# A change to a kernel

A Trainium2 kernel in raw Bass. Each change is traced through the code before it is run; then its result is given, and at the end why.

## The inputs

From the reference program:

~~~python
kernel_name = 'mk_vit_tower_d1_tok_img1024_r4_2f1231'
~~~

The reference program's inputs, by name, type and shape:

~~~text
x: float32 [16, 3, 96, 96]
L0_tok_W: float32 [256, 768]
L0_tok_b: float32 [256]
L0_tok_cls_token: float32 [1, 1, 256]
L0_tok_pos_embedding: float32 [1, 37, 256]
L0_attn_Wq: float32 [256, 1024]
L0_attn_Wk: float32 [256, 512]
L0_attn_Wv: float32 [256, 512]
L0_attn_Wo: float32 [1024, 256]
L0_ffn_shared_up: float32 [2, 128, 256]
L0_ffn_shared_down: float32 [2, 256, 128]
L0_ffn_routed_up: float32 [16, 128, 256]
L0_ffn_routed_down: float32 [16, 256, 128]
L0_ffn_router_w: float32 [16, 256]
~~~

## The kernel

This version passes the check below. Parts that the changes do not touch are left out, as marked.

~~~python
from contextlib import ExitStack
import concourse.bass as bass
from concourse import mybir
F32 = mybir.dt.float32
F32R = mybir.dt.float32r
BF16 = mybir.dt.bfloat16
ALU = mybir.AluOpType
ACT = mybir.ActivationFunctionType
AX_X = mybir.AxisListType.X
P = 128
IMAGES, PATCHES, TOKENS = 16, 36, 37
HALVES = 2
HT = IMAGES // HALVES * TOKENS
T = IMAGES * TOKENS
GROUPS = (3, 3, 2)
NG = HALVES * len(GROUPS)
GN = [g * TOKENS for g in GROUPS] * HALVES
G0 = [sum(GN[:g]) for g in range(NG)]
GMAX = max(GN)
TILES = -(-T // P)
TN = [min(P, T - i * P) for i in range(TILES)]
HID = 256
KH = HID // P
KP = 3 * 16 * 16 // P
# ... lines 25 to 30 stand in the diff
EXPW = KH * P + HID
SPLIT_RING = 4
WARM_UPS = 6
# ... lines 34 to 36 left out
MASKED = -1.0e30
EPS = 1e-5
QKV = (NH + 2 * NKV) * D
CHUNK = 512
# ... lines 41 to 45 left out
SCALE = float(D) ** -0.5
def build(nc, xT, wpT, aux_w, aux_sel, w_qkv, w_o, w_ffn, w_r, cos_t, sin_t, ident_in, mask_in, out):
    outer = ExitStack()
    with outer:
        def sb(name, shape, dt=F32, scope=outer):
# ... lines 51 to 66 stand in the diff
        wo_lo = sb("wo_lo", [P, NH, HID], F32R)
        wr_sb = sb("wr_sb", [P, KH, NROUTED])
        h = sb("h", [P, TILES, HID])
        hn = sb("hn", [P, 2, HID])
        hnT = sb("hnT", [P, KH, T])
        hnT_hi = sb("hnT_hi", [P, KH, T], F32R)
        hnT_lo = sb("hnT_lo", [P, KH, T], F32R)
        v_sb = sb("v_sb", [P, NG, NKV * D])
        stats = sb("stats", [P, 2 * TILES, 6])
        mv = sb("mv", [P, 2 * TILES, 2])
        vare = sb("vare", [P, 2 * TILES])
        lnv = sb("lnv", [P, 2 * TILES])
# ... lines 79 to 85 stand in the diff
        rsum = sb("rsum", [P, TILES])
        rinv = sb("rinv", [P, TILES])
        rlog = sb("rlog", [P, TILES, NROUTED])
        rexp = sb("rexp", [P, TILES, NROUTED + PADS])
        rrest = sb("rrest", [P, TILES, NROUTED + PADS])
        rtop = sb("rtop", [P, TILES, 8])
        gate = sb("gate", [P, TILES, NROUTED])
# ... lines 93 to 98 stand in the diff
        heads_lo = sb("heads_lo", [P, NH, T], F32R, late)
        att = ExitStack()
        wqkv_sb = sb("wqkv_sb", [P, KH, QKV], F32, att)
# ... lines 102 to 108 stand in the diff
        probs = sb("probs", [GMAX, 2, NH, GMAX], F32, att)
        probsT = sb("probsT", [GMAX, 2, NH, GMAX], F32, att)
        att.close()
# ... lines 112 to 115 left out
        act = sb("act", [P, ACT_RING, SPAN], F32, ffn)
        act_hi = sb("act_hi", [P, ACT_RING, SPAN], F32R, ffn)
# ... lines 118 to 124 stand in the diff
        l_aux = sem("l_aux")
        l_const = sem("l_const")
        l_qkv = [sem(f"l_qkv{c}") for c in range(QKV // CHUNK)]
# ... lines 128 to 130 left out
        l_ffn = [sem(f"l_ffn{n}") for n in range(6)]
        s_out = sem("s_out")
# ... lines 133 to 139 stand in the diff
        wo_lo_made = sem("wo_lo_made")
        zeros_made = sem("zeros_made")
        tok_made = sem("tok_made")
        h_kept = sem("h_kept")
# ... lines 144 to 155 left out
        qk_made = sem("qk_made")
        qk_swapped = sem("qk_swapped")
        qk_cos = sem("qk_cos")
        qk_sin = sem("qk_sin")
        qk_roped = sem("qk_roped")
# ... lines 161 to 170 stand in the diff
        pT_kept = sem("pT_kept")
        pv_made = sem("pv_made")
        pv_hi_kept = sem("pv_hi_kept")
        pv_lo_kept = sem("pv_lo_kept")
# ... lines 175 to 195 left out
        y_made = sem("y_made")
        y_added = sem("y_added")
# ... lines 198 to 204 stand in the diff
            else:
                a = KP * P * i + k * TN[i]
            return slice(a, a + TN[i])
        def load_chunk(queue, what, k):
            if what == "wp":
                queue.dma_start(wp_sb[:, k, :], wpT[:, k, :]).then_inc(l_wp[k], 16)
            else:
# ... lines 212 to 226 stand in the diff
            return slice(G0[g], G0[g] + GN[g])
        def half(b):
            return slice(b * HT, (b + 1) * HT)
        def tiles_with(t):
            return -(-t // P)
        def groups_with(t):
            return sum(G0[g] < t for g in range(NG))
        def quad(buf, g, c):
            return buf[0:GN[g], g % 2, QUAD * c:QUAD * c + QUAD, 0:GN[g]]
        def quad_bank(n, g, rows=None):
            return bank[n][0:rows or GN[g], 0:QUAD * GN[g]].rearrange("p (h t) -> p h t", h=QUAD)
        def per_head(buf, g, c):
            return buf[0:GN[g], g, QUAD * c:QUAD * c + QUAD].unsqueeze(2).broadcast_to([GN[g], QUAD, GN[g]])
# ... lines 240 to 260 left out
        def _(sp):
            def load_projection(c):
                cs = slice(c * CHUNK, (c + 1) * CHUNK)
                sp.dma_start(wqkv_sb[:, :, cs], w_qkv[:, c, :, :]).then_inc(l_qkv[c], 16)
            for k in range(KP):
                load_chunk(sp, ("wp", "x")[k % 2], k)
            sp.dma_start(auxs_sb[:], aux_sel).then_inc(l_aux, 16)
            sp.dma_start(ident[:], ident_in).then_inc(l_const, 16)
            load_projection(QKV_ORDER[0])
            sp.dma_start(mask_f[:], mask_in).then_inc(l_const, 16)
            load_projection(QKV_ORDER[1])
            sp.dma_start(cos_sb[:], cos_t).then_inc(l_rope, 16)
            sp.dma_start(sin_sb[:], sin_t).then_inc(l_rope, 16)
            for c in QKV_ORDER[2:]:
# ... lines 275 to 281 stand in the diff
            for n, (a, z) in enumerate(OUT_STORES):
                sp.wait_ge(y_added, ND - NP + n + 1)
                rows = TN[z - 1]
                sp.dma_start(out[a * P:(z - 1) * P + rows, :].rearrange("(i p) c -> p i c", p=rows),
                             h[0:rows, a:z, :]).then_inc(s_out, 16)
            sp.wait_ge(s_out, 16 * len(OUT_STORES))
        @block.gpsimd
        def _(pool):
            def qkv_low(n):
                c = QKV_ORDER[n]
                cs = slice(c * CHUNK, (c + 1) * CHUNK)
                pool.wait_ge(qkv_hi_made, n + 1)
                nc.gpsimd.tensor_tensor(wqkv_lo[:, :, cs], wqkv_sb[:, :, cs], wqkv_hi[:, :, cs].bitcast(F32),
                                        ALU.subtract).then_inc(qkv_lo_made, 1)
            def sine(n):
# ... lines 297 to 304 stand in the diff
                nc.gpsimd.tensor_tensor(quad(probs, g, c), quad(probs, g, c), per_head(sinv, g, c),
                                        ALU.mult).then_inc(sc_norm, 1)
            def low_parts(e):
                pool.wait_ge(l_ffn[e // 3], 16)
                pool.wait_ge(exp_hi_made, e + 1)
                if e == 2:
                    pool.wait_ge(sc_made, 2 * NG)
                nc.gpsimd.tensor_tensor(exp_lo[:, e % SPLIT_RING, :], ffn_sb[:, e, :],
                                        exp_hi[:, e % SPLIT_RING, :].bitcast(F32),
# ... lines 314 to 332 stand in the diff
            for n in range(0, 3):
                low_parts(n)
            normalise(4, 0)
            normalise(4, 1)
            low_parts(3)
            normalise(5, 0)
            normalise(5, 1)
            for n in range(4, 18):
                low_parts(n)
        @block.scalar
        def _(act_e):
            for k in range(KP):
                load_chunk(act_e, ("x", "wp")[k % 2], k)
            act_e.dma_start(aux_sb[:], aux_w).then_inc(l_aux, 16)
            for i in range(EARLY, TILES):
                late_x = slice(KP * P * i, KP * (P * i + TN[i]))
                act_e.dma_start(x_sb[:, late_x], xT[:, late_x]).then_inc(l_later_x[i - EARLY], 16)
            def qkv_high(n):
                c = QKV_ORDER[n]
                cs = slice(c * CHUNK, (c + 1) * CHUNK)
                act_e.wait_ge(l_qkv[c], 16)
                nc.scalar.activation(wqkv_hi[:, :, cs], wqkv_sb[:, :, cs], ACT.Copy).then_inc(qkv_hi_made, 1)
            def keep_tokens(i):
                act_e.wait_ge(hn_made, i + 1)
                nc.scalar.activation(h[0:TN[i], i, :], token_bank(i)[0:TN[i], 0:HID], ACT.Copy).then_inc(h_kept, 1)
            def inv_std(n):
                r = slice(0, TN[n % TILES])
                act_e.wait_ge(vare_made, n + 1)
                nc.scalar.activation(lnv[r, n:n + 1], vare[r, n:n + 1], ACT.Ln, scale=-2.0).then_inc(ln_made, 1)
                act_e.wait_ge(ln_made, n + 1)
                nc.scalar.activation(y0[r, n:n + 1], lnv[r, n:n + 1], ACT.Exp, scale=-0.5).then_inc(y0_made, 1)
            def turned_high(n):
# ... lines 365 to 371 stand in the diff
            def keep_turned(n):
                i = n % TILES
                act_e.wait_ge(lo_made, n + 1)
                src = turned_bank(n)[:, 0:KH * TN[i]].rearrange("p (k t) -> p k t", k=KH)
                nc.scalar.activation(hnT[:, :, tile(i)], src, ACT.Copy).then_inc(hnT_kept, 1)
            def wo_high():
                act_e.wait_ge(l_wo, 16)
                nc.scalar.activation(wo_hi[:], wo_sb[:], ACT.Copy).then_inc(wo_hi_made, 1)
            def swap(n):
# ... lines 381 to 400 stand in the diff
                                     ACT.Copy).then_inc(pv_hi_kept, 1)
            def high_parts(e):
                act_e.wait_ge(l_ffn[e // 3], 16)
                if e >= SPLIT_RING:
                    act_e.wait_ge(y_made, drain(e - SPLIT_RING, NP - 1) + 1)
                nc.scalar.activation(exp_hi[:, e % SPLIT_RING, :], ffn_sb[:, e, :], ACT.Copy).then_inc(exp_hi_made, 1)
            def gelu(u):
                e, b = UNITS[u]
                r, n = u % ACT_RING, SPANS[b][1] - SPANS[b][0]
                act_e.wait_ge(up_made, u + 1)
                if u >= ACT_RING:
                    act_e.wait_ge(act_lo_made, u - ACT_RING + 1)
                nc.scalar.activation(act[:, r, 0:n], bank[up_bank(u)][:, 0:n], ACT.Gelu).then_inc(act_made, 1)
                if u >= ACT_RING:
                    act_e.wait_ge(y_made, drained_by(u - ACT_RING))
                nc.scalar.activation(act_hi[:, r, 0:n], bank[up_bank(u)][:, 0:n], ACT.Gelu).then_inc(act_hi_made, 1)
            def router_exp():
                act_e.wait_ge(r_less, 1)
                nc.scalar.activation(rexp[:, :, 0:NROUTED], rlog[:], ACT.Exp).then_inc(r_exp, 1)
# ... lines 420 to 426 left out
            inv_std(2)
# ... lines 428 to 430 left out
            turned_high(2)
            keep_tokens(1)
# ... lines 433 to 480 stand in the diff
            high_parts(0)
            exps(3, 0)
            keep_pT(2, 0)
            exps(3, 1)
            exps(4, 0)
            for n in range(1, 4):
                high_parts(n)
            heads_high(2, 0)
            keep_pT(2, 1)
            keep_pT(3, 0)
            exps(4, 1)
            heads_high(2, 1)
            inv_std(5)
            keep_pT(3, 1)
            exps(5, 0)
            heads_high(3, 0)
            heads_high(3, 1)
            exps(5, 1)
            turned_high(5)
            keep_turned(5)
            inv_std(6)
            keep_pT(4, 0)
            keep_pT(4, 1)
            inv_std(7)
            heads_high(4, 0)
            heads_high(4, 1)
            keep_pT(5, 0)
            turned_high(6)
            keep_pT(5, 1)
            turned_high(7)
            keep_turned(6)
            keep_turned(7)
            heads_high(5, 0)
            heads_high(5, 1)
            inv_std(8)
            turned_high(8)
            inv_std(9)
            gelu(0)
            turned_high(9)
# ... lines 520 to 524 left out
            high_parts(4)
# ... lines 526 to 554 left out
        def _(dve):
# ... lines 556 to 571 left out
            def norm_apply(n):
# ... lines 573 to 576 left out
                nc.vector.tensor_scalar(vyy[r, one], y0[r, one], y0[r, one], vare[r, one],
                                        ALU.mult, ALU.mult).then_inc(vyy_made, 1)
                dve.wait_ge(vyy_made, n + 1)
                nc.vector.tensor_scalar(rstd[r, one], vyy[r, one], 1.5, y0[r, one],
                                        ALU.add, ALU.mult).then_inc(rstd_made, 1)
# ... lines 582 to 584 left out
                nc.vector.tensor_scalar(hn[r, n % 2, :], normed(n), mv[r, n, 0:1], rstd[r, one],
                                        ALU.subtract, ALU.mult).then_inc(hn_made, 1)
            def turned_low(n):
                i = n % TILES
                dve.wait_ge(hi_made, n + 1)
                src = turned_bank(n)[:, 0:KH * TN[i]].rearrange("p (k t) -> p k t", k=KH)
# ... lines 591 to 608 stand in the diff
                    if n > first:
                        rope_add(n - 1)
                rope_add(last - 1)
# ... lines 612 to 630 stand in the diff
                dve.wait_ge(pv_hi_kept, 2 * g + c + 1)
                hs = slice(QUAD * c, QUAD * c + QUAD)
                nc.vector.tensor_tensor(heads_lo[:, hs, group(g)], quad_bank(c, g, P),
                                        heads_hi[:, hs, group(g)].bitcast(F32), ALU.subtract).then_inc(pv_lo_kept, 1)
            def add_residual(i):
                dve.wait_ge(wo_made, i + 1)
                r = slice(0, TN[i])
                nc.vector.tensor_tensor(h[r, i, :], turned_bank(TILES + i)[r, 0:HID], h[r, i, :],
                                        ALU.add).then_inc(h_added, 1)
            per_expert = [P, TILES, NROUTED]
            def router_less_max():
                logits = bank[7][0:P, 0:TILES * NROUTED].rearrange("p (i r) -> p i r", i=TILES)
                dve.wait_ge(rl_made, TILES)
                nc.vector.tensor_reduce(rmax[:], logits, AX_X, ALU.max).then_inc(r_max, 1)
# ... lines 645 to 674 left out
            def add_expert(e, p):
# ... lines 676 to 683 left out
                for k, i in enumerate(PIECES[p]):
                    r = slice(0, TN[i])
                    y = y_bank(d)[r, k * HID:(k + 1) * HID]
                    if e < NSHARED:
                        last = nc.vector.tensor_tensor(h[r, i, :], y, h[r, i, :], ALU.add)
                    else:
                        one = slice(e - NSHARED, e - NSHARED + 1)
                        last = nc.vector.scalar_tensor_tensor(h[r, i, :], y, gate[r, i, one], h[r, i, :],
                                                              ALU.mult, ALU.add)
                last.then_inc(y_added, 1)
            def make_zeros():
                nc.vector.memset(zeros[:], 0.0).then_inc(zeros_made, 1)
            def split_added():
                dve.wait_ge(l_aux, 32)
                nc.vector.tensor_copy(aux_high[64:128, :], aux_sb[64:128, :]).then_inc(c_aux_high, 1)
                nc.vector.tensor_copy(aux_pick[:].rearrange("p (i t) -> p i t", t=TOKENS),
                                      auxs_sb[:].unsqueeze(1).broadcast_to([P, IMAGES, TOKENS])).then_inc(c_pick, 1)
                nc.vector.tensor_copy(aux_parts[0:64, :], aux_sb[0:64, :]).then_inc(c_aux, 1)
# ... lines 702 to 713 stand in the diff
            def zero_logits():
                dve.wait_ge(pT_kept, 2 * NG)
                nc.vector.memset(bank[7][0:P, 0:TILES * NROUTED], 0.0).then_inc(rl_zeroed, 1)
# ... lines 717 to 724 left out
            turned_low(0)
            norm_stats(3)
            norm_stats(4)
            turned_low(1)
            turned_low(2)
# ... lines 730 to 797 stand in the diff
            less_max(4, 0)
            inv_sum(2, 1)
            inv_sum(3, 0)
            inv_sum(3, 1)
            add_residual(0)
            norm_stats(5)
            less_max(4, 1)
            heads_low(2, 0)
            less_max(5, 0)
            heads_low(2, 1)
            norm_apply(5)
            less_max(5, 1)
            heads_low(3, 0)
            heads_low(3, 1)
            turned_low(5)
            inv_sum(4, 0)
            inv_sum(4, 1)
            inv_sum(5, 0)
            inv_sum(5, 1)
            add_residual(1)
            norm_stats(6)
            add_residual(2)
            norm_stats(7)
            norm_apply(6)
            norm_apply(7)
            heads_low(4, 0)
            heads_low(4, 1)
            turned_low(6)
            turned_low(7)
            heads_low(5, 0)
            heads_low(5, 1)
            zero_logits()
            add_residual(3)
            norm_stats(8)
            norm_apply(8)
            add_residual(4)
            norm_stats(9)
            norm_apply(9)
            turned_low(8)
            turned_low(9)
# ... lines 838 to 914 left out
        def _(pe):
            def three(ps, pairs, more=False):
                for n, (a_hi, a_lo, b_hi, b_lo) in enumerate(pairs):
                    for m, (a, b) in enumerate(((a_hi, b_hi), (a_hi, b_lo), (a_lo, b_hi))):
                        last = nc.tensor.matmul(ps, a, b, start=(n == 0 and m == 0),
                                                stop=(n == len(pairs) - 1 and m == 2 and not more))
                return last
# ... lines 922 to 944 left out
            def turn_norm(n):
                i = n % TILES
                if n == 0:
                    pe.wait_ge(l_const, 32)
                pe.wait_ge(hn_made, n + 1)
                if 2 <= n < TILES:
                    pe.wait_ge(lo_made, n - 1)
                for k in range(KH):
                    last = nc.tensor.transpose(turned_bank(n)[:, k * TN[i]:(k + 1) * TN[i]],
# ... lines 954 to 973 stand in the diff
                    pe.wait_ge(qkv_lo_made, 4)
                if g >= 2:
                    pe.wait_ge(v_kept, g - 1)
                else:
                    pe.wait_ge(h_kept, TILES)
                vs = slice(ROPED * D, QKV)
                three(bank[g % 2][0:GN[g], :],
# ... lines 981 to 1008 stand in the diff
            def attend(g, c):
# ... lines 1010 to 1017 stand in the diff
                        bank[c][:, 2 * j * GN[g]:2 * (j + 1) * GN[g]].rearrange("p (h t) -> p h t", h=2),
                        v_sb[0:GN[g], g, kv * D:(kv + 1) * D],
                        probsT[0:GN[g], g % 2, 2 * kv:2 * kv + 2, 0:GN[g]], start=True, stop=True)
                last.then_inc(pv_made, 1)
            def project_out(i):
# ... lines 1023 to 1029 stand in the diff
                      [(heads_hi[:, k, tile(i)], heads_lo[:, k, tile(i)], wo_hi[:, k, :], wo_lo[:, k, :])
                       for k in range(NH)]).then_inc(wo_made, 1)
            def route(i):
# ... lines 1033 to 1036 left out
                for k in range(KH):
                    last = nc.tensor.matmul(bank[7][0:TN[i], i * NROUTED:(i + 1) * NROUTED], hnT[:, k, tile(i)],
                                            wr_sb[:, k, :], start=(k == 0), stop=(k == KH - 1))
                last.then_inc(rl_made, 1)
# ... lines 1041 to 1054 left out
            def down(e, p):
# ... lines 1056 to 1066 left out
                for k, i in enumerate(PIECES[p]):
                    a = slice(i * P - SPANS[b][0], i * P - SPANS[b][0] + TN[i])
                    last = three(y_bank(d)[0:TN[i], k * HID:(k + 1) * HID],
                                 [(act_hi[:, act_slot(x, b), a], act_lo[:, act_slot(x, b), a],
                                   exp_hi[:, x % SPLIT_RING, KH * P:], exp_lo[:, x % SPLIT_RING, KH * P:]) for x in both])
                last.then_inc(y_made, 1)
# ... lines 1073 to 1078 left out
            turn_norm(0)
            tokens_added(3)
            tokens(4)
# ... lines 1082 to 1127 stand in the diff
            attend(1, 1)
            scores(3, 1)
            scores(4, 0)
            project_out(0)
            scores(4, 1)
            attend(2, 0)
            turn_probs(2, 1)
            turn_probs(3, 0)
            scores(5, 0)
            attend(2, 1)
            turn_probs(3, 1)
            attend(3, 0)
            scores(5, 1)
            attend(3, 1)
            turn_norm(5)
            project_out(1)
            project_out(2)
            turn_probs(4, 0)
            turn_probs(4, 1)
            attend(4, 0)
            attend(4, 1)
            turn_probs(5, 0)
            turn_probs(5, 1)
            turn_norm(6)
            turn_norm(7)
            attend(5, 0)
            attend(5, 1)
            project_out(3)
            project_out(4)
            route(0)
            turn_norm(8)
            for n in range(0, 4):
                up(n)
            turn_norm(9)
# ... lines 1162 to 1292 left out
~~~

## The check

Each version is built for the chip and then run in the instruction-level simulator with its race detector on. The run must end, and the outputs must be finite and agree with the reference within bounds. A version can fail by a data race, a semaphore race, a deadlock, NaN or inf, wrong values, a read of memory that it has not written, or a refusal by the build. The simulator fills memory that was never written with NaN and refuses most reads of bytes that still belong to an earlier tile.

## Change 1, to the kernel above

~~~diff
--- before.py
+++ after.py
@@ -25,6 +25,7 @@
 D = 128
 NH, NKV = 8, 4
 ROPED = NH + NKV
+PAIRS = ROPED // 2
 QUAD = 4
 NSHARED, NROUTED, TOPK = 2, 16, 4
 NEXP = NSHARED + NROUTED
@@ -51,16 +52,9 @@
             return scope.enter_context(nc.sbuf_tensor(name, shape, dt))
         def sem(name):
             return outer.enter_context(nc.semaphore(name))
-        aux_sb = sb("aux_sb", [P, HID])
-        aux_parts = sb("aux_parts", [P, HID], F32R)
-        aux_high = sb("aux_high", [P, HID], F32R)
-        auxs_sb = sb("auxs_sb", [P, TOKENS])
-        aux_pick = sb("aux_pick", [P, T], F32R)
         ident = sb("ident", [P, P])
         zeros = sb("zeros", [P, CHUNK], BF16)
-        ident_b = sb("ident_b", [P, P], BF16)
         mask_f = sb("mask_f", [GMAX, GMAX])
-        mask_b = sb("mask_b", [GMAX, QUAD, GMAX], BF16)
         cos_sb = sb("cos_sb", [P, HT])
         sin_sb = sb("sin_sb", [P, HT])
         wo_hi = sb("wo_hi", [P, NH, HID], F32R)
@@ -79,7 +73,7 @@
         y0 = sb("y0", [P, 2 * TILES])
         vyy = sb("vyy", [P, 2 * TILES])
         rstd = sb("rstd", [P, 2 * TILES])
-        smax = sb("smax", [GMAX, NG, NH])
+        slow = sb("slow", [GMAX, NG, NH])
         ssum = sb("ssum", [GMAX, NG, NH])
         sinv = sb("sinv", [GMAX, NG, NH])
         rmax = sb("rmax", [P, TILES])
@@ -93,6 +87,11 @@
         early = ExitStack()
         x_sb = sb("x_sb", [P, KP * T], F32, early)
         wp_sb = sb("wp_sb", [P, KP, HID], F32, early)
+        aux_sb = sb("aux_sb", [P, HID], F32, early)
+        aux_parts = sb("aux_parts", [P, HID], F32R, early)
+        aux_high = sb("aux_high", [P, HID], F32R, early)
+        auxs_sb = sb("auxs_sb", [P, TOKENS], F32, early)
+        aux_pick = sb("aux_pick", [P, T], F32R, early)
         early.close()
         late = ExitStack()
         heads_hi = sb("heads_hi", [P, NH, T], F32R, late)
@@ -102,7 +101,7 @@
         wqkv_hi = sb("wqkv_hi", [P, KH, QKV], F32R, att)
         wqkv_lo = sb("wqkv_lo", [P, KH, QKV], F32R, att)
         qk = sb("qk", [P, ROPED, T], F32, att)
-        swapped = sb("swapped", [P, 3, HT], F32, att)
+        swapped = sb("swapped", [P, 3, 2, HT], F32, att)
         unsplit = ExitStack()
         wo_sb = sb("wo_sb", [P, NH, HID], F32, unsplit)
         unsplit.close()
@@ -118,7 +117,9 @@
         act_lo = sb("act_lo", [P, ACT_RING, SPAN], F32R, ffn)
         ffn.close()
         late.close()
-        bank = [outer.enter_context(nc.psum_tensor(f"bank{n}", [P, CHUNK], F32)) for n in range(8)]
+        bank = [outer.enter_context(nc.psum_tensor(f"bank{n}", [P, CHUNK], F32)) for n in range(4)]
+        bank_pair = [outer.enter_context(nc.psum_tensor(f"bank{n}_{n + 1}", [P, 2, CHUNK], F32)) for n in (4, 6)]
+        bank += [pair[:, j, :] for pair in bank_pair for j in range(2)]
         l_x = [sem(f"l_x{k}") for k in range(KP)]
         l_later_x = [sem(f"l_later_x{i}") for i in range(EARLY, TILES)]
         l_wp = [sem(f"l_wp{k}") for k in range(KP)]
@@ -133,7 +134,6 @@
         c_pick = sem("c_pick")
         c_aux_high = sem("c_aux_high")
         c_aux = sem("c_aux")
-        c_made = sem("c_made")
         qkv_hi_made = sem("qkv_hi_made")
         qkv_lo_made = sem("qkv_lo_made")
         wo_hi_made = sem("wo_hi_made")
@@ -161,10 +161,8 @@
         v_made = sem("v_made")
         v_kept = sem("v_kept")
         sc_made = sem("sc_made")
-        sc_max = sem("sc_max")
         sc_less = sem("sc_less")
         sc_exp = sem("sc_exp")
-        sc_sum = sem("sc_sum")
         sc_inv = sem("sc_inv")
         sc_norm = sem("sc_norm")
         pT_turned = sem("pT_turned")
@@ -198,7 +196,7 @@
         EXPERT_LOADS = [(a, a + 3) for a in range(0, NEXP, 3)]
         OUT_STORES = [(0, 2), (2, 4), (4, TILES)]
         QKV_ORDER = (0, 2, 1, 3)
-        ROPE_ORDER = [0, 8, 1, 2, 9, 3, 4, 10, 5, 6, 11, 7]
+        ROPE_ORDER = [(0, 8), (1, 2), (3, 9), (4, 10), (5, 6), (7, 11)]
         def patches(i, k):
             if i < EARLY:
                 a = (k * EARLY + i) * P
@@ -212,15 +210,16 @@
                 early = slice(k * EARLY * P, (k + 1) * EARLY * P)
                 queue.dma_start(x_sb[:, early], xT[:, early]).then_inc(l_x[k], 16)
         def token_bank(i):
-            return bank[(0, 1, 6, 7, 0)[i]]
+            return bank[(0, 1, 6, 5, 0)[i]]
         def rope_unit(n):
-            return n // ROPED, ROPE_ORDER[n % ROPED]
-        def rope_bank(n):
-            return 4 + n % 4 if n < ROPED else 4 + n % 2
-        def rope_before(n):
-            if n < ROPED:
-                return n - 4 if n >= 4 else None
-            return max(m for m in range(n) if rope_bank(m) == rope_bank(n))
+            return n // PAIRS, ROPE_ORDER[n % PAIRS]
+        def rope_banks(n):
+            return bank_pair[(n + 1) % 2]
+        def pair_of(buf, n):
+            b, (first, second) = rope_unit(n)
+            return buf[:, first:second + 1:second - first, half(b)]
+        def turned_probs(g, c):
+            return c if g < 2 else 6 + c
         def tile(i):
             return slice(i * P, i * P + TN[i])
         def group(g):
@@ -275,7 +274,7 @@
                 load_projection(c)
             sp.dma_start(wo_sb[:], w_o).then_inc(l_wo, 16)
             sp.dma_start(wr_sb[:], w_r).then_inc(l_wr, 16)
-            sp.wait_ge(qk_made, HALVES * ROPED)
+            sp.wait_ge(qk_made, HALVES * PAIRS)
             sp.wait_ge(v_made, NG)
             for n, (a, z) in enumerate(EXPERT_LOADS):
                 sp.dma_start(ffn_sb[:, a:z, :], w_ffn[:, a:z, :]).then_inc(l_ffn[n], 16)
@@ -297,8 +296,8 @@
                 if n == 0:
                     pool.wait_ge(l_rope, 32)
                 pool.wait_ge(qk_swapped, n + 1)
-                nc.gpsimd.tensor_tensor(swapped[:, n % 3, :], swapped[:, n % 3, :], sin_sb[:],
-                                        ALU.mult).then_inc(qk_sin, 1)
+                nc.gpsimd.tensor_tensor(swapped[:, n % 3], swapped[:, n % 3],
+                                        sin_sb[:].unsqueeze(1).broadcast_to([P, 2, HT]), ALU.mult).then_inc(qk_sin, 1)
             def normalise(g, c):
                 pool.wait_ge(sc_exp, 2 * g + c + 1)
                 pool.wait_ge(sc_inv, 2 * g + c + 1)
@@ -314,19 +313,16 @@
                                         ALU.subtract).then_inc(exp_lo_made, 1)
             for n in range(0, 4):
                 qkv_low(n)
-            for n in range(0, 15):
+            for n in range(0, 7):
                 sine(n)
             normalise(0, 0)
-            sine(15)
+            sine(7)
             normalise(0, 1)
-            for n in range(16, 20):
+            for n in range(8, 12):
                 sine(n)
             normalise(1, 0)
             normalise(1, 1)
-            sine(20)
             normalise(2, 0)
-            for n in range(21, 24):
-                sine(n)
             normalise(2, 1)
             normalise(3, 0)
             normalise(3, 1)
@@ -365,7 +361,7 @@
                 i = n % TILES
                 act_e.wait_ge(hnT_turned, n + 1)
                 if n >= TILES:
-                    act_e.wait_ge(qk_made, HALVES * ROPED)
+                    act_e.wait_ge(qk_made, HALVES * PAIRS)
                     act_e.wait_ge(v_made, NG)
                 src = turned_bank(n)[:, 0:KH * TN[i]].rearrange("p (k t) -> p k t", k=KH)
                 nc.scalar.activation(hnT_hi[:, :, tile(i)], src, ACT.Copy).then_inc(hi_made, 1)
@@ -381,20 +377,25 @@
                 act_e.wait_ge(qk_made, n + 1)
                 if n >= 3:
                     act_e.wait_ge(qk_roped, n - 2)
-                ps = bank[rope_bank(n)]
-                nc.scalar.activation(swapped[0:64, n % 3, :], ps[64:128, 0:HT], ACT.Copy)
-                nc.scalar.activation(swapped[64:128, n % 3, :], ps[0:64, 0:HT], ACT.Copy).then_inc(qk_swapped, 1)
+                ps = rope_banks(n)
+                nc.scalar.activation(swapped[0:64, n % 3], ps[64:128, :, 0:HT], ACT.Copy)
+                nc.scalar.activation(swapped[64:128, n % 3], ps[0:64, :, 0:HT], ACT.Copy).then_inc(qk_swapped, 1)
             def keep_v(g):
                 act_e.wait_ge(v_made, g + 1)
                 nc.scalar.activation(v_sb[0:GN[g], g, :], bank[g % 2][0:GN[g], :], ACT.Copy).then_inc(v_kept, 1)
             def exps(g, c):
                 act_e.wait_ge(sc_less, 2 * g + c + 1)
-                nc.scalar.activation(quad(probs, g, c), quad(probs, g, c), ACT.Exp, scale=SCALE).then_inc(sc_exp, 1)
+                for j in range(QUAD):
+                    hd = QUAD * c + j
+                    scores_of = probs[0:GN[g], g % 2, hd, 0:GN[g]]
+                    last = nc.scalar.activation(scores_of, scores_of, ACT.Exp, bias=slow[0:GN[g], g, hd:hd + 1], scale=-1.0,
+                                                accum_out=ssum[0:GN[g], g, hd:hd + 1])
+                last.then_inc(sc_exp, 1)
             def keep_pT(g, c):
                 act_e.wait_ge(pT_turned, 2 * g + c + 1)
                 if g >= 2:
                     act_e.wait_ge(pv_made, 2 * (g - 2) + c + 1)
-                nc.scalar.activation(quad(probsT, g, c), quad_bank(6 + c, g), ACT.Copy).then_inc(pT_kept, 1)
+                nc.scalar.activation(quad(probsT, g, c), quad_bank(turned_probs(g, c), g), ACT.Copy).then_inc(pT_kept, 1)
             def heads_high(g, c):
                 act_e.wait_ge(pv_made, 2 * g + c + 1)
                 nc.scalar.activation(heads_hi[:, QUAD * c:QUAD * c + QUAD, group(g)], quad_bank(c, g, P),
@@ -433,48 +434,40 @@
             keep_tokens(2)
             inv_std(3)
             inv_std(4)
-            swap(0)
             keep_tokens(3)
             keep_tokens(4)
-            for n in range(1, 4):
-                swap(n)
+            swap(0)
+            swap(1)
             turned_high(3)
             turned_high(4)
-            swap(4)
-            swap(5)
+            swap(2)
             keep_v(0)
-            for n in range(6, 9):
-                swap(n)
+            swap(3)
             wo_high()
             keep_v(1)
             keep_v(2)
-            for n in range(9, 12):
-                swap(n)
+            swap(4)
+            swap(5)
             keep_v(3)
             exps(0, 0)
             keep_v(4)
-            for n in range(12, 15):
-                swap(n)
+            swap(6)
             exps(0, 1)
-            swap(15)
-            swap(16)
+            swap(7)
             keep_v(5)
-            swap(17)
-            swap(18)
+            swap(8)
             exps(1, 0)
-            swap(19)
+            swap(9)
             keep_pT(0, 0)
             keep_pT(0, 1)
             exps(1, 1)
             exps(2, 0)
-            swap(20)
-            swap(21)
+            swap(10)
             exps(2, 1)
             heads_high(0, 0)
             heads_high(0, 1)
+            swap(11)
             keep_pT(1, 0)
-            swap(22)
-            swap(23)
             keep_pT(1, 1)
             heads_high(1, 0)
             heads_high(1, 1)
@@ -591,18 +584,15 @@
                 nc.vector.tensor_tensor(hnT_lo[:, :, tile(i)], src, hnT_hi[:, :, tile(i)].bitcast(F32),
                                         ALU.subtract).then_inc(lo_made, 1)
             def cosine(n):
-                b, head = rope_unit(n)
                 if n == 0:
                     dve.wait_ge(l_rope, 32)
                 dve.wait_ge(qk_swapped, n + 1)
-                nc.vector.tensor_tensor(qk[:, head, half(b)], bank[rope_bank(n)][:, 0:HT], cos_sb[:],
-                                        ALU.mult).then_inc(qk_cos, 1)
+                nc.vector.tensor_tensor(pair_of(qk, n), rope_banks(n)[:, :, 0:HT],
+                                        cos_sb[:].unsqueeze(1).broadcast_to([P, 2, HT]), ALU.mult).then_inc(qk_cos, 1)
             def rope_add(n):
-                b, head = rope_unit(n)
                 dve.wait_ge(qk_cos, n + 1)
                 dve.wait_ge(qk_sin, n + 1)
-                nc.vector.tensor_tensor(qk[:, head, half(b)], qk[:, head, half(b)], swapped[:, n % 3, :],
-                                        ALU.add).then_inc(qk_roped, 1)
+                nc.vector.tensor_tensor(pair_of(qk, n), pair_of(qk, n), swapped[:, n % 3], ALU.add).then_inc(qk_roped, 1)
             def rope(first, last):
                 for n in range(first, last):
                     cosine(n)
@@ -612,19 +602,19 @@
             def less_max(g, c):
                 if g == 0 and c == 0:
                     dve.wait_ge(wo_lo_made, 1)
+                if g == 0 and c == 0:
+                    dve.wait_ge(l_const, 32)
                 dve.wait_ge(sc_made, 2 * g + c + 1)
-                nc.vector.tensor_reduce(smax[0:GN[g], g, QUAD * c:QUAD * c + QUAD], quad_bank(2 + c, g),
-                                        AX_X, ALU.max).then_inc(sc_max, 1)
-                dve.wait_ge(sc_max, 2 * g + c + 1)
                 if g >= 2:
                     dve.wait_ge(pT_turned, 2 * (g - 2) + c + 1)
-                nc.vector.tensor_tensor(quad(probs, g, c), quad_bank(2 + c, g), per_head(smax, g, c),
-                                        ALU.subtract).then_inc(sc_less, 1)
+                for j in range(QUAD):
+                    hd = QUAD * c + j
+                    last = nc.vector.tensor_tensor_reduce(
+                        probs[0:GN[g], g % 2, hd, 0:GN[g]], bank[2 + c][0:GN[g], j * GN[g]:(j + 1) * GN[g]],
+                        mask_f[0:GN[g], 0:GN[g]], -SCALE, -MASKED, ALU.add, ALU.min, slow[0:GN[g], g, hd:hd + 1])
+                last.then_inc(sc_less, 1)
             def inv_sum(g, c):
                 dve.wait_ge(sc_exp, 2 * g + c + 1)
-                nc.vector.tensor_reduce(ssum[0:GN[g], g, QUAD * c:QUAD * c + QUAD], quad(probs, g, c),
-                                        AX_X, ALU.add).then_inc(sc_sum, 1)
-                dve.wait_ge(sc_sum, 2 * g + c + 1)
                 nc.vector.reciprocal(sinv[0:GN[g], g, QUAD * c:QUAD * c + QUAD],
                                      ssum[0:GN[g], g, QUAD * c:QUAD * c + QUAD]).then_inc(sc_inv, 1)
             def heads_low(g, c):
@@ -702,12 +692,6 @@
                 dve.wait_ge(c_aux_high, 1)
                 nc.vector.tensor_tensor(aux_parts[64:128, :], aux_sb[64:128, :], aux_high[64:128, :].bitcast(F32),
                                         ALU.subtract).then_inc(c_aux, 1)
-            def constants(n):
-                if n == 0:
-                    dve.wait_ge(l_const, 32)
-                    nc.vector.tensor_copy(ident_b[:], ident[:]).then_inc(c_made, 1)
-                else:
-                    nc.vector.tensor_copy(mask_b[:], mask_f[:].unsqueeze(1).broadcast_to([GMAX, QUAD, GMAX])).then_inc(c_made, 1)
             def wo_low():
                 dve.wait_ge(wo_hi_made, 1)
                 nc.vector.tensor_tensor(wo_lo[:], wo_sb[:], wo_hi[:].bitcast(F32), ALU.subtract).then_inc(wo_lo_made, 1)
@@ -730,68 +714,46 @@
             norm_apply(3)
             norm_apply(4)
             cosine(0)
-            constants(0)
+            cosine(1)
+            turned_low(3)
             rope_add(0)
-            for n in range(1, 4):
-                cosine(n)
-            turned_low(3)
             rope_add(1)
-            constants(1)
+            cosine(2)
+            turned_low(4)
             rope_add(2)
+            cosine(3)
             rope_add(3)
+            wo_low()
             cosine(4)
+            less_max(0, 0)
             cosine(5)
-            turned_low(4)
             rope_add(4)
             rope_add(5)
-            for n in range(6, 9):
-                cosine(n)
-            for n in range(6, 9):
-                rope_add(n)
-            wo_low()
+            inv_sum(0, 0)
+            less_max(0, 1)
+            cosine(6)
+            less_max(1, 0)
+            rope_add(6)
+            inv_sum(0, 1)
+            cosine(7)
+            less_max(1, 1)
+            rope_add(7)
+            cosine(8)
+            less_max(2, 0)
+            rope_add(8)
             cosine(9)
-            less_max(0, 0)
+            rope_add(9)
+            less_max(2, 1)
             cosine(10)
-            cosine(11)
-            for n in range(9, 12):
-                rope_add(n)
-            inv_sum(0, 0)
-            cosine(12)
-            less_max(0, 1)
-            rope_add(12)
-            cosine(13)
-            cosine(14)
-            less_max(1, 0)
-            rope_add(13)
-            rope_add(14)
-            inv_sum(0, 1)
-            cosine(15)
-            cosine(16)
-            less_max(1, 1)
-            rope_add(15)
-            rope_add(16)
-            cosine(17)
-            less_max(2, 0)
-            cosine(18)
-            rope_add(17)
-            rope_add(18)
-            cosine(19)
-            inv_sum(1, 0)
-            rope_add(19)
-            inv_sum(1, 1)
-            less_max(2, 1)
-            inv_sum(2, 0)
-            cosine(20)
-            cosine(21)
             less_max(3, 0)
-            rope_add(20)
-            rope_add(21)
+            rope_add(10)
             heads_low(0, 0)
             heads_low(0, 1)
-            cosine(22)
-            cosine(23)
-            rope_add(22)
-            rope_add(23)
+            cosine(11)
+            rope_add(11)
+            inv_sum(1, 0)
+            inv_sum(1, 1)
+            inv_sum(2, 0)
             heads_low(1, 0)
             heads_low(1, 1)
             less_max(3, 1)
@@ -954,20 +916,21 @@
                                                hn[0:TN[i], n % 2, k * P:(k + 1) * P], ident[0:TN[i], 0:TN[i]])
                 last.then_inc(hnT_turned, 1)
             def project(n):
-                b, head = rope_unit(n)
-                if n % ROPED == 0:
+                b, heads = rope_unit(n)
+                if n % PAIRS == 0:
                     pe.wait_ge(lo_made, tiles_with((b + 1) * HT))
-                if n < ROPED:
-                    pe.wait_ge(qkv_lo_made, QKV_ORDER.index(head * D // CHUNK) + 1)
-                before = rope_before(n)
-                if before is not None:
-                    pe.wait_ge(qk_cos, before + 1)
-                elif n >= 2:
-                    pe.wait_ge(h_kept, n + 1)
-                cs = slice(head * D, (head + 1) * D)
-                three(bank[rope_bank(n)][:, 0:HT],
-                      [(wqkv_hi[:, k, cs], wqkv_lo[:, k, cs], hnT_hi[:, k, half(b)], hnT_lo[:, k, half(b)])
-                       for k in range(KH)]).then_inc(qk_made, 1)
+                if n >= 2:
+                    pe.wait_ge(qk_cos, n - 1)
+                else:
+                    pe.wait_ge(h_kept, 3 + n)
+                for j, head in enumerate(heads):
+                    if n < PAIRS:
+                        pe.wait_ge(qkv_lo_made, QKV_ORDER.index(head * D // CHUNK) + 1)
+                    cs = slice(head * D, (head + 1) * D)
+                    last = three(rope_banks(n)[:, j, 0:HT],
+                                 [(wqkv_hi[:, k, cs], wqkv_lo[:, k, cs], hnT_hi[:, k, half(b)], hnT_lo[:, k, half(b)])
+                                  for k in range(KH)])
+                last.then_inc(qk_made, 1)
             def values(g):
                 pe.wait_ge(lo_made, tiles_with(G0[g] + GN[g]))
                 if g == 0:
@@ -981,28 +944,29 @@
                       [(hnT_hi[:, k, group(g)], hnT_lo[:, k, group(g)], wqkv_hi[:, k, vs], wqkv_lo[:, k, vs])
                        for k in range(KH)]).then_inc(v_made, 1)
             def scores(g, c):
-                pe.wait_ge(qk_roped, ROPED * (g // len(GROUPS)) + (c + 1) * ROPED // 2)
+                pe.wait_ge(qk_roped, PAIRS * (g // len(GROUPS)) + (c + 1) * PAIRS // 2)
                 if g == 0:
-                    pe.wait_ge(c_made, 2)
                     pe.wait_ge(lo_made, TILES)
                 if g:
                     pe.wait_ge(sc_less, 2 * (g - 1) + c + 1)
-                nc.tensor.matmul(quad_bank(2 + c, g), ident_b[0:GN[g], 0:GN[g]],
-                                 mask_b[0:GN[g], :, 0:GN[g]], start=True, stop=False, skip_group_check=True)
                 for j in range(QUAD):
                     hd = QUAD * c + j
                     last = nc.tensor.matmul(bank[2 + c][0:GN[g], j * GN[g]:(j + 1) * GN[g]],
                                             qk[:, hd, group(g)], qk[:, NH + hd * NKV // NH, group(g)],
-                                            start=False, stop=(j == QUAD - 1), skip_group_check=True)
+                                            start=True, stop=True)
                 last.then_inc(sc_made, 1)
             def turn_probs(g, c):
                 pe.wait_ge(sc_norm, 2 * g + c + 1)
-                if g:
+                if g == 0:
+                    pe.wait_ge(v_kept, NG)
+                elif g == 1:
+                    pe.wait_ge(pv_lo_kept, c + 1)
+                elif g == 2:
+                    pe.wait_ge(qk_cos, HALVES * PAIRS)
+                else:
                     pe.wait_ge(pT_kept, 2 * (g - 1) + c + 1)
-                else:
-                    pe.wait_ge(qk_cos, ROPED)
                 for j in range(QUAD):
-                    last = nc.tensor.transpose(bank[6 + c][0:GN[g], j * GN[g]:(j + 1) * GN[g]],
+                    last = nc.tensor.transpose(bank[turned_probs(g, c)][0:GN[g], j * GN[g]:(j + 1) * GN[g]],
                                                probs[0:GN[g], g % 2, QUAD * c + j, 0:GN[g]],
                                                ident[0:GN[g], 0:GN[g]])
                 last.then_inc(pT_turned, 1)
@@ -1010,8 +974,6 @@
                 pe.wait_ge(pT_kept, 2 * g + c + 1)
                 if g:
                     pe.wait_ge(pv_lo_kept, 2 * (g - 1) + c + 1)
-                else:
-                    pe.wait_ge(v_kept, NG)
                 for j in range(2):
                     kv = 2 * c + j
                     last = nc.tensor.matmul(
@@ -1023,7 +985,7 @@
                 pe.wait_ge(pv_lo_kept, 2 * groups_with(i * P + TN[i]))
                 if i == 0:
                     pe.wait_ge(wo_lo_made, 1)
-                    pe.wait_ge(qk_cos, HALVES * ROPED)
+                    pe.wait_ge(qk_cos, HALVES * PAIRS)
                 if i >= 2:
                     pe.wait_ge(hnT_kept, i - 1)
                 three(turned_bank(TILES + i)[0:TN[i], 0:HID],
@@ -1082,46 +1044,38 @@
             tokens_added(4)
             turn_norm(1)
             turn_norm(2)
-            for n in range(0, 3):
-                project(n)
+            project(0)
             turn_norm(3)
             turn_norm(4)
-            for n in range(3, 7):
-                project(n)
+            project(1)
+            project(2)
             values(0)
-            project(7)
-            project(8)
+            project(3)
             values(1)
             values(2)
-            for n in range(9, 12):
-                project(n)
+            project(4)
+            project(5)
             scores(0, 0)
             values(3)
             values(4)
-            project(12)
-            project(13)
+            project(6)
             scores(0, 1)
-            project(14)
             scores(1, 0)
             scores(1, 1)
-            project(15)
-            project(16)
+            project(7)
             values(5)
-            project(17)
-            project(18)
+            project(8)
             scores(2, 0)
             turn_probs(0, 0)
-            project(19)
+            project(9)
             turn_probs(0, 1)
             scores(2, 1)
-            project(20)
             scores(3, 0)
-            project(21)
+            project(10)
             attend(0, 0)
             attend(0, 1)
+            project(11)
             turn_probs(1, 0)
-            project(22)
-            project(23)
             turn_probs(1, 1)
             turn_probs(2, 0)
             attend(1, 0)
~~~

### Trace

1. The hunks in order.
- Constants: `PAIRS = 6`.
- SBUF: `ident_b` and `mask_b` go; `aux_*` moves into the `early` scope; `smax` becomes `slow`; `swapped` becomes `[P, 3, 2, HT]`.
- PSUM: banks 4 to 7 become two tensors of two banks.
- Semaphores: `c_made`, `sc_max`, `sc_sum` go.
- Helpers: `ROPE_ORDER` holds pairs, `token_bank(3)` goes from 7 to 5, and `rope_banks`, `pair_of`, `turned_probs` are new.
- SP waits for 12 `qk_made`.
- Pool: paired `sine` and a new order of sines and `normalise`.
- ACT: paired `swap`; `exps` per head with bias and accumulator; `keep_pT` from the new bank; new order.
- DVE: paired `cosine` and `rope_add`; `less_max` as four `tensor_tensor_reduce`; shorter `inv_sum`; new order.
- PE: paired `project`, `scores` without the mask matmul, new waits in `turn_probs`, `attend` without `v_kept`, new order.

2. Do the moved aux buffers get overwritten while in use? `early` holds 14208 B of `x_sb`, 6144 of `wp_sb` and 5588 of aux, 25940 in all. `heads_hi` is 8*592*4 = 18944 B, so aux lies under `heads_lo`, which ends at 37888. `heads_low(0, 0)` writes there after `pv_hi_kept`, which follows `pv_made`, which follows the token matmuls in PE order. Matmuls complete in program order by the Trainium skill's page on TensorE. Closed.

3. Do the pair slices name the right heads? `first:second + 1:second - first` gives 0:9:8 = {0, 8}, 1:3:1 = {1, 2}, 3:10:6 = {3, 9}, 4:11:6 = {4, 10}, {5, 6} and 7:12:4 = {7, 11}. All twelve occur once. `scores(g, 0)` waits for three pairs, heads 0, 8, 1, 2, 3, 9, and needs q 0 to 3 with k 8 and 9. For g = 3 it waits for 6 + 3 = 9. Correct.

4. Are the PSUM pairs safe? `project(0)` uses 6 and 7, `project(1)` 4 and 5. `h_kept >= 3` covers token bank 6, `h_kept >= 4` covers token bank 5. For n >= 2, `qk_cos >= n - 1` is `cosine(n-2)`, which itself waited for `swap(n-2)`. Each matmul writes 296 fp32 within one bank. A VectorE instruction here takes one PSUM input. Closed.

5. Does the new softmax compute the same? `less_max` gives -SCALE*(s + mask) and its minimum, held in `slow`; `exps` gives exp(-that + slow), so exp(SCALE*(s + mask - max)). `ssum` is the accumulator output. `mask_f` is covered by `l_const >= 32`. The values agree.

6. `swapped` slots: `swap(3)` waits `qk_roped >= 1`, `swap(11)` waits `qk_roped >= 9`, which is `rope_add(8)` on the same slot 2. Closed.

7. Does the early schedule move? PE runs `project(0)`, the turns, `project(1)`, `project(2)`, whose wait is `qk_cos >= 1`; ACT's `swap(0)`, `swap(1)` follow `keep_tokens(4)`; DVE's `cosine(0)`, `cosine(1)`, `turned_low(3)` match. `less_max(0, 0)` needs `scores(0, 0)`, behind `project(5)`, whose `qk_cos >= 4` is met by `cosine(3)`. `less_max(0, 1)` needs `scores(0, 1)` with `qk_roped >= 6`, met by `rope_add(5)`. No cycle so far.

8. Middle trip. `less_max(2, 0)` waits `pT_turned >= 1`, that is `turn_probs(0, 0)`, with `sc_norm >= 1` and `v_kept >= 6`. Pool's `normalise(0, 0)` follows `sine(6)` and needs `sc_inv >= 1`, given by `inv_sum(0, 0)` earlier on DVE. `keep_v(5)` on ACT follows `swap(7)`. Met. `less_max(2, 1)` waits `pT_turned >= 2`; `inv_sum(0, 1)` stands before it and `normalise(0, 1)` precedes `sine(8)`. Met.

9. Next, `cosine(10)` and then `less_max(3, 0)` on DVE. Its wait is `dve.wait_ge(pT_turned, 2 * (g - 2) + c + 1)` = 2*1 + 0 + 1 = 3. The increments are one per `turn_probs` in PE order: (0, 0), (0, 1), (1, 0). The third is `turn_probs(1, 0)`. What does that need?

10. `turn_probs(1, 0)` first waits `pe.wait_ge(sc_norm, 2 * g + c + 1)` = 3, so `normalise(1, 0)` on Pool. That waits `sc_inv >= 3`. The third increment comes from `inv_sum(1, 0)`, since only `inv_sum(0, 0)` and `inv_sum(0, 1)` have run. The new DVE order is `less_max(3, 0)`, `rope_add(10)`, `heads_low(0, 0)`, `heads_low(0, 1)`, `cosine(11)`, `rope_add(11)`, `inv_sum(1, 0)`. The increment thus stands behind the very wait that needs it, on one in-order queue. The removed lines had `inv_sum(1, 0)` and `inv_sum(1, 1)` before `less_max(3, 0)`.

11. Could anything else raise `sc_inv`? It is incremented in `inv_sum` only, and every DVE call between `wo_low` and `less_max(3, 0)` is printed. No hidden call lies in that stretch. The count stays at 2.

12. A second cycle stands beside it: `elif g == 1: pe.wait_ge(pv_lo_kept, c + 1)` needs 1, given by `heads_low(0, 0)`, also behind `less_max(3, 0)`. The change moved turned probabilities of group 1 into banks 0 and 1, so this wait is new. Either cycle alone is enough.

13. Remaining places. `swapped` grows 3552 B while `ident_b`, `mask_b` and the aux move give back more, so space is not at issue. The SP wait of 12 matches 12 `qk_made` increments. `turn_probs(2, c)` waits all 12 `qk_cos` before banks 6 and 7, which is right.

14. Nothing traced before `less_max(3, 0)` races or reads unwritten bytes. DVE is forecast to stop at `pT_turned >= 3` with the count at 2, Pool at `sc_inv >= 3`, and PE at `turn_probs(1, 0)`. This holds on every schedule, so a deadlock is the forecast; a refusal of the new reduce operand form by the build is the lesser possibility.

Verdict before the run: it deadlocks (chance of passing: 3 in 100).

### Result

The version deadlocked.

~~~text
DeadlockException: Deadlock detected!
simulate(): machine quiescent with 26 timeline(s) still parked — deadlock:
  core 0 I-127: parked on SemWait { wait: SyncWait { sync_type: semaphore, id: 162, ant_name: Some("sc_inv"), wait_mode: sem_ge_imm, wait_value: Some(3), wait_reg: None }, receive_overhead_ns: 35 }
  core 0 I-1709: parked on SemWait { wait: SyncWait { sync_type: semaphore, id: 163, ant_name: Some("sc_norm"), wait_mode: sem_ge_imm, wait_value: Some(3), wait_reg: None }, receive_overhead_ns: 12 }
  core 0 I-368: parked on SemWait { wait: SyncWait { sync_type: semaphore, id: 164, ant_name: Some("pT_turned"), wait_mode: sem_ge_imm, wait_value: Some(3), wait_reg: None }, receive_overhead_ns: 8 }
[cut]
~~~

## Trying a fix

Steps 9, 10 and 12 found it: I-1709 is `turn_probs(1, 0)` at `sc_norm` 3, I-127 `normalise(1, 0)` at `sc_inv` 3, and I-368 is `keep_pT(1, 0)` on ACT, at the same `pT_turned` 3 that `less_max(3, 0)` waits for. `less_max(3, 0)` must follow `heads_low(0, 0)` and `inv_sum(1, 0)`; the other timelines are cut.

~~~diff
--- before.py
+++ after.py
@@ -746,5 +746,4 @@
             less_max(2, 1)
             cosine(10)
-            less_max(3, 0)
             rope_add(10)
             heads_low(0, 0)
@@ -755,4 +754,5 @@
             inv_sum(1, 1)
             inv_sum(2, 0)
+            less_max(3, 0)
             heads_low(1, 0)
             heads_low(1, 1)
~~~

With `less_max(3, 0)` after `inv_sum(2, 0)`, both cycles open: the moved wait follows `heads_low(0, 0)` and `inv_sum(1, 0)`. Its first consumers, `scores(4, 0)` and `exps(3, 0)`, stand behind nothing that DVE needs earlier, and `less_max(3, 1)` still follows it, so the `sc_less` counts keep their order. The later trip through group 5 traces clear. What remains is a race or wrong value in the paired ropes or new softmax that the deadlock hid, or a left-out bank helper. Chance of passing: 88 in 100.

The patched version passed the check.

The run confirms the new place of `less_max(3, 0)` and the checked values; no chip ran the patched version. It cures both cycles and keeps the change. It gives up some early placement: directly after `inv_sum(1, 0)` would do by the code. The forecast's "stand behind nothing that DVE needs earlier" is false as worded: `scores(4, 0)` follows `attend(0, 0)`, which `heads_low(0, 0)` needs; no such need follows `scores(4, 0)`.

## Why change 1 failed

The deciding rule is in the code: an engine that waits cannot reach a later increment in its own stream. The Trainium skill's PSUM page says that the VectorE queue is strict FIFO. A chip would thus hang on the same counts (not run).

Before the change, `inv_sum(1, 0)` and `inv_sum(1, 1)` stood ahead of `less_max(3, 0)`, and `turn_probs` did not wait for `pv_lo_kept`.

The trace in hindsight. The forecast was right. Steps 9 and 10 decided it, and step 11 rightly found that the stretch from `wo_low` to `less_max(3, 0)` is fully printed.

Step 12's second cycle, through `pv_lo_kept` and `heads_low(0, 0)`, is true by the code, but PE parked on the earlier `sc_norm` wait, so the message does not show it. No run tested that cycle alone.

Step 5 gave the operand meaning of `tensor_tensor_reduce` without a printed definition. The deadlock ended the build doubt of step 14, since the program ran in the simulator, and the pass of the patched version bears out the values. The turned banks, which step 4 does not trace, are in left-out lines.

To carry over. When calls on an in-order engine queue are reordered, list for each wait the chain of increments it needs through the other engines. Check that none of them is issued later on the same queue, here `inv_sum(1, 0)` behind `less_max(3, 0)`.
